# Node-degree and slot-index one-hot counting in the preparation phase: the high-part one-hots move from the Scalar engine to the Vector engine, in fp16 with a buffer twice as deep

A Trainium2 kernel in raw Bass, reviewed for correctness before it was run.

## The reference

~~~python
import numpy as np
import jax
import jax.numpy as jnp
def _softmax(x, axis=-1):
    return jax.nn.softmax(x, axis=axis)
def _gelu(x):
    return jax.nn.gelu(x, approximate=True)
def _silu(x):
    return jax.nn.silu(x)
def _sigmoid(x):
    return jax.nn.sigmoid(x)
def _layernorm(x, axis=-1, eps=1e-05):
    m = jnp.mean(x, axis=axis, keepdims=True)
    v = jnp.var(x, axis=axis, keepdims=True)
    return (x - m) / jnp.sqrt(v + eps)
def _scatter_add(tgt, idx, src, axis=0):
    return tgt.at[idx].add(src)
def _segment_sum(src, seg, n):
    return jax.ops.segment_sum(src, seg, n)
kernel_name = 'mk_gnn_resnorm_d2_gnn_r64_321876'
def setup_inputs(seed: int=0):
    np.random.seed(seed)
    _w = jnp.asarray
    def _rec_inputs():
        import jax
        import jax.numpy as jnp
        _gk = jax.random.key(seed)
        x = -0.000202 + 1 * jax.random.normal(jax.random.fold_in(_gk, 1), (50000, 128), jnp.float32)
        src = jax.random.randint(jax.random.fold_in(_gk, 2), (25000,), 0, 50000, jnp.int32)
        dst = jnp.minimum((50000 * jax.random.uniform(jax.random.fold_in(_gk, 3), (25000,)) ** 2.0).astype(jnp.int32), 49999)
        _o = jnp.argsort(dst, stable=True)
        src = src[_o]
        dst = dst[_o]
        edge_attr_32 = 0.000196303 + 1.00016 * jax.random.normal(jax.random.fold_in(_gk, 11), (25000, 32), jnp.float32)
        return (x, src, dst, edge_attr_32)
    x, src, dst, edge_attr_32 = _rec_inputs()
    def _L0_gnn_setup():
        import jax, jax.numpy as jnp
        import numpy as np
        N_NODES = 50000
        N_EDGES = 12500
        NINP = 128
        D2 = 2 * NINP
        EPS = 1e-12
        def _l2norm(x):
            n = jnp.sqrt(jnp.sum(x * x, axis=-1, keepdims=True))
            return x / jnp.maximum(n, EPS)
        def _gcn_conv(x, W, b, src, dst, dinv):
            h = x @ W
            norm = dinv[src] * dinv[dst]
            agg = jax.ops.segment_sum(h[src] * norm[:, None], dst, num_segments=x.shape[0])
            agg = agg + (dinv * dinv)[:, None] * h
            return agg + b
        key = jax.random.key(seed)
        ks = jax.random.split(key, 11)
        s1 = 1.0 / np.sqrt(NINP)
        s2 = 1.0 / np.sqrt(D2)
        return {'node_embedding': jax.random.normal(ks[0], (N_NODES, NINP), jnp.float32), 'edge_index': jax.random.randint(ks[1], (2, N_EDGES), 0, N_NODES, dtype=jnp.int64), 'W1': jax.random.normal(ks[2], (NINP, D2), jnp.float32) * s1, 'b1': jnp.zeros((D2,), jnp.float32), 'Wf1': jax.random.normal(ks[3], (D2, D2), jnp.float32) * s2, 'bf1': jnp.zeros((D2,), jnp.float32), 'Wf2': jax.random.normal(ks[4], (D2, D2), jnp.float32) * s2, 'bf2': jnp.zeros((D2,), jnp.float32), 'W2': jax.random.normal(ks[5], (D2, NINP), jnp.float32) * s2, 'b2': jnp.zeros((NINP,), jnp.float32)}
    _L0_gnn_all = _L0_gnn_setup()
    _L0_gnn_in = {k: v for k, v in _L0_gnn_all.items() if k in ('W1', 'b1', 'Wf1', 'bf1', 'Wf2', 'bf2', 'W2', 'b2')}
    del _L0_gnn_all
    def _L1_gnn_setup():
        import jax, jax.numpy as jnp
        import numpy as np
        N, E = (50000, 12500)
        D_IN, HID, H, C, E_DIM = (128, 128, 4, 32, 32)
        key = jax.random.key(seed)
        ks = jax.random.split(key, 16)
        def lin(k, fan_in, fan_out):
            return jax.random.normal(k, (fan_in, fan_out), jnp.float32) / np.sqrt(fan_in)
        return {'x': jax.random.normal(ks[0], (N, D_IN), jnp.float32), 'edge_index': jax.random.randint(ks[1], (2, E), 0, N, jnp.int32), 'edge_attr': jax.random.normal(ks[2], (E, E_DIM), jnp.float32), 'Wq': lin(ks[3], D_IN, HID), 'bq': jnp.zeros((HID,), jnp.float32), 'Wk': lin(ks[4], D_IN, HID), 'bk': jnp.zeros((HID,), jnp.float32), 'Wv': lin(ks[5], D_IN, HID), 'bv': jnp.zeros((HID,), jnp.float32), 'We': lin(ks[6], E_DIM, HID), 'Wskip': lin(ks[7], D_IN, HID), 'bskip': jnp.zeros((HID,), jnp.float32), 'W1': lin(ks[8], HID, HID), 'b1': jnp.zeros((HID,), jnp.float32), 'W2': lin(ks[9], HID, HID), 'b2': jnp.zeros((HID,), jnp.float32)}
    _L1_gnn_all = _L1_gnn_setup()
    _L1_gnn_in = {k: v for k, v in _L1_gnn_all.items() if k in ('Wq', 'bq', 'Wk', 'bk', 'Wv', 'bv', 'We', 'Wskip', 'bskip', 'W1', 'b1', 'W2', 'b2')}
    del _L1_gnn_all
    return {'x': x, 'src': src, 'dst': dst, 'edge_attr_32': edge_attr_32, 'L0_gnn_W1': _L0_gnn_in['W1'], 'L0_gnn_b1': _L0_gnn_in['b1'], 'L0_gnn_Wf1': _L0_gnn_in['Wf1'], 'L0_gnn_bf1': _L0_gnn_in['bf1'], 'L0_gnn_Wf2': _L0_gnn_in['Wf2'], 'L0_gnn_bf2': _L0_gnn_in['bf2'], 'L0_gnn_W2': _L0_gnn_in['W2'], 'L0_gnn_b2': _L0_gnn_in['b2'], 'L1_gnn_Wq': _L1_gnn_in['Wq'], 'L1_gnn_bq': _L1_gnn_in['bq'], 'L1_gnn_Wk': _L1_gnn_in['Wk'], 'L1_gnn_bk': _L1_gnn_in['bk'], 'L1_gnn_Wv': _L1_gnn_in['Wv'], 'L1_gnn_bv': _L1_gnn_in['bv'], 'L1_gnn_We': _L1_gnn_in['We'], 'L1_gnn_Wskip': _L1_gnn_in['Wskip'], 'L1_gnn_bskip': _L1_gnn_in['bskip'], 'L1_gnn_W1': _L1_gnn_in['W1'], 'L1_gnn_b1': _L1_gnn_in['b1'], 'L1_gnn_W2': _L1_gnn_in['W2'], 'L1_gnn_b2': _L1_gnn_in['b2']}
def reference(x, src, dst, edge_attr_32, L0_gnn_W1, L0_gnn_b1, L0_gnn_Wf1, L0_gnn_bf1, L0_gnn_Wf2, L0_gnn_bf2, L0_gnn_W2, L0_gnn_b2, L1_gnn_Wq, L1_gnn_bq, L1_gnn_Wk, L1_gnn_bk, L1_gnn_Wv, L1_gnn_bv, L1_gnn_We, L1_gnn_Wskip, L1_gnn_bskip, L1_gnn_W1, L1_gnn_b1, L1_gnn_W2, L1_gnn_b2):
    import jax
    import jax.numpy as jnp
    def _L0_gnn_ref(node_embedding, edge_index, W1, b1, Wf1, bf1, Wf2, bf2, W2, b2):
        import jax, jax.numpy as jnp
        import numpy as np
        N_NODES = 50000
        N_EDGES = 12500
        NINP = 128
        D2 = 2 * NINP
        EPS = 1e-12
        def _l2norm(x):
            n = jnp.sqrt(jnp.sum(x * x, axis=-1, keepdims=True))
            return x / jnp.maximum(n, EPS)
        def _gcn_conv(x, W, b, src, dst, dinv):
            h = x @ W
            norm = dinv[src] * dinv[dst]
            agg = jax.ops.segment_sum(h[src] * norm[:, None], dst, num_segments=x.shape[0])
            agg = agg + (dinv * dinv)[:, None] * h
            return agg + b
        src, dst = (edge_index[0], edge_index[1])
        n = node_embedding.shape[0]
        deg = jax.ops.segment_sum(jnp.ones(src.shape[0], node_embedding.dtype), dst, num_segments=n) + 1.0
        dinv = jax.lax.rsqrt(deg)
        x = _gcn_conv(node_embedding, W1, b1, src, dst, dinv)
        x = _l2norm(x)
        def f(z):
            z1 = _gcn_conv(z, Wf1, bf1, src, dst, dinv)
            z1 = _l2norm(z1)
            return _gcn_conv(z1, Wf2, bf2, src, dst, dinv) + z
        k1 = f(x)
        k2 = f(x + 0.5 * k1)
        k3 = f(x + 0.5 * k2)
        k4 = f(x + k3)
        x = x + (k1 + 2.0 * k2 + 2.0 * k3 + k4) / 6.0
        return _gcn_conv(x, W2, b2, src, dst, dinv)
    def _L1_gnn_ref(x, edge_index, edge_attr, Wq, bq, Wk, bk, Wv, bv, We, Wskip, bskip, W1, b1, W2, b2):
        import jax, jax.numpy as jnp
        import numpy as np
        N, E = (50000, 12500)
        D_IN, HID, H, C, E_DIM = (128, 128, 4, 32, 32)
        src, dst = (edge_index[0], edge_index[1])
        n = x.shape[0]
        q = (x @ Wq + bq).reshape(n, H, C)
        k = (x @ Wk + bk).reshape(n, H, C)
        v = (x @ Wv + bv).reshape(n, H, C)
        e = (edge_attr @ We).reshape(-1, H, C)
        kj = k[src] + e
        vj = v[src] + e
        alpha = jnp.einsum('ehc,ehc->eh', q[dst], kj) / np.sqrt(C)
        amax = jax.ops.segment_max(alpha, dst, num_segments=n)
        amax = jnp.where(jnp.isfinite(amax), amax, 0.0)
        ex = jnp.exp(alpha - amax[dst])
        denom = jax.ops.segment_sum(ex, dst, num_segments=n)
        alpha = ex / (denom[dst] + 1e-16)
        agg = jax.ops.segment_sum(vj * alpha[:, :, None], dst, num_segments=n)
        out = agg.reshape(n, HID) + (x @ Wskip + bskip)
        h = jax.nn.gelu(out @ W1 + b1, approximate=True)
        h = jax.nn.gelu(h @ W2 + b2, approximate=True)
        return out + h
    edge_index = jnp.stack([src, dst])
    x = _layernorm(x + _L0_gnn_ref(x, edge_index, L0_gnn_W1, L0_gnn_b1, L0_gnn_Wf1, L0_gnn_bf1, L0_gnn_Wf2, L0_gnn_bf2, L0_gnn_W2, L0_gnn_b2), axis=-1)
    x = _layernorm(x + _L1_gnn_ref(x, edge_index, edge_attr_32, L1_gnn_Wq, L1_gnn_bq, L1_gnn_Wk, L1_gnn_bk, L1_gnn_Wv, L1_gnn_bv, L1_gnn_We, L1_gnn_Wskip, L1_gnn_bskip, L1_gnn_W1, L1_gnn_b1, L1_gnn_W2, L1_gnn_b2), axis=-1)
    return x
_drawn_inputs = setup_inputs
def setup_inputs(seed=0):
    import zlib
    import numpy as np
    out = dict(_drawn_inputs(seed))
    spreads = {'L0_gnn_b1': (0.0, 0.364),
     'L0_gnn_bf1': (0.0, 0.1),
     'L0_gnn_bf2': (0.0, 0.1),
     'L0_gnn_b2': (0.0, 0.1),
     'L1_gnn_bq': (0.0, 0.731),
     'L1_gnn_bk': (0.0, 0.8),
     'L1_gnn_bv': (0.0, 0.1),
     'L1_gnn_bskip': (0.0, 0.1),
     'L1_gnn_b1': (0.0, 0.308),
     'L1_gnn_b2': (0.0, 0.1)}
    factors = {}
    for name, (base, spread) in spreads.items():
        noise = np.random.default_rng([zlib.crc32(name.encode()), seed]).standard_normal(out[name].shape)
        drawn = base * np.exp(spread * noise) if base else spread * noise
        out[name] = jnp.asarray(drawn.astype(out[name].dtype))
    for name, factor in factors.items():
        out[name] = (out[name] * factor).astype(out[name].dtype)
    return out
~~~

## The kernel before

This version passed the check below.

Parts that the change does not touch are left out, as marked.

~~~python
import concourse.bass as bass
from concourse import mybir
F32 = mybir.dt.float32
F32R = mybir.dt.float32r
BF16 = mybir.dt.bfloat16
I32 = mybir.dt.int32
ALU = mybir.AluOpType
ACT = mybir.ActivationFunctionType
AX = mybir.AxisListType
P = 128
NODES, EDGES = 50000, 25000
D, H2 = 128, 256
HEADS, HC, ED = 4, 32, 32
TE = -(-EDGES // P)
TL = -(-(-(-NODES // P) - TE) // 8) * 8
TN = TE + TL
SLOTS, NPAD = TE * P, TN * P
FILL = NPAD
XW = D + 2
NONE = 1 << 28
L2_EPS, LN_EPS, DEN_EPS = 1e-12, 1e-5, 1e-16
NEG = -3.0e38
RK = (0.5, 0.5, 1.0)
def skewed(eng, count, steps, ring=4, unrolled=False):
    most = max(lag for lag, _ in steps)
    head = -(-(most + ring) // ring) * ring
    turns = (count - head) // ring
    def turn(t, residue):
        for lag, body in steps:
            j = t - lag
            if not isinstance(j, int) or 0 <= j < count:
                body(j, (residue - lag) % ring)
    if unrolled or turns < 1:
        for t in range(count + most):
            turn(t, t % ring)
        return
    for t in range(head):
        turn(t, t % ring)
    end = head + ring * turns
    with eng.Fori(head, end - ring + 1, ring) as i:
        for c in range(ring):
            turn(i + c, c)
    for t in range(end, count + most):
        turn(t, t % ring)
def pool_wait(pool, sem, value, apart):
    pool.wait_ge(sem, value)
    if not isinstance(value, int):
        pool.sem_inc(apart, 1)
class Counts:
    def __init__(self):
        self.total = {}
    def phase(self, count, rates, ring=4):
        return Phase(self, count, rates, ring)
class Phase:
    def __init__(self, counts, count, rates, ring):
        self.counts, self.count, self.ring = counts, count, ring
        self.rate = {name: n for name, n in rates.items() if n}
        self.base = dict(counts.total)
        for name, n in self.rate.items():
            if name.endswith("*"):
                for s in range(ring):
                    uses = len(range(s, count, ring))
                    counts.total[name[:-1] + str(s)] = counts.total.get(name[:-1] + str(s), 0) + n * uses
            else:
# ... lines 65 to 68 left out
    def ring_at(self, name, j, s, back=0):
        rate = self.rate[name + "*"]
        return (j - s) * (rate // self.ring) + (self.base.get(name + str(s), 0) + rate * (1 - back))
    def end(self, name):
        return self.counts_at_end(name)
    def counts_at_end(self, name):
        return self.base.get(name, 0) + self.rate[name] * self.count
    def ring_end(self, name, s):
        return self.base.get(name + str(s), 0) + self.rate[name + "*"] * len(range(s, self.count, self.ring))
def staggered(eng, blocks, size, early, steps, unrolled=False):
    def there(b, q):
        return not isinstance(b, int) or (0 <= b < blocks if early[q] else 0 < b <= blocks)
    def turn(b, odd, q):
        for lag, body in steps:
# ... lines 83 to 90 left out
    end = 4 if unrolled else 4 + (blocks - 4) // 2 * 2
    if not unrolled:
        with eng.Fori(4, end - 1, 2) as b:
            for odd in range(2):
# ... lines 95 to 101 left out
class StaggerPhase:
# ... lines 103 to 106 left out
    def at(self, name, b, q, n=None):
        r = self.rates[name]
        own = r[q] if n is None else n
        late = sum(x for x, e in zip(r, self.early) if not e)
        if isinstance(b, int) and b == 0:
            return self.base.get(name, 0) + sum(x for x, e in zip(r[:q], self.early) if e) + own
        if isinstance(b, int) and b == self.blocks:
            before = sum(x for x, e in zip(r[:q], self.early) if not e)
        else:
            before = sum(r[:q])
        return b * sum(r) + (self.base.get(name, 0) - late + before + own)
    def back(self, b, q, n):
        size = len(self.early)
        if not isinstance(b, int):
            return (b, q - n) if q >= n else (b - 1, q - n + size)
        while n:
# ... lines 123 to 132 left out
def gnn_kernel(nc, a, out):
    tensors = {}
    def sb(name, shape, dt=F32):
        return nc.alloc_sbuf_tensor(name, list(shape), dt)
    def dram(name, shape, dt=F32):
        return nc.dram_tensor(name, list(shape), dt, kind="Internal").ap()
    class Sems(dict):
        def __missing__(self, name):
            self[name] = nc.alloc_semaphore(name)
            return self[name]
    S = Sems()
# ... lines 144 to 170 left out
    psum = [nc.alloc_psum_tensor(f"bank{i}", [P, 512], F32) for i in range(8)]
    from contextlib import ExitStack
    m = dict(locals(), **tensors)
    with ExitStack() as passing:
        def early(name, shape, dt=F32):
            m[name] = passing.enter_context(nc.sbuf_tensor(name, list(shape), dt))
        for name in ("own_row", "src_i", "dst_i", "zero_i", "free_i", "slot_id_i"):
            early(name, [P, TE], I32)
        early("node_pos", [P, TN], I32)
        for name, ks, width in (("w1", 1, H2), ("wf1", 2, H2), ("wf2", 2, H2), ("w2", 2, D)):
            early(name + "_hi", [P, ks, width], F32R)
            early(name + "_lo", [P, ks, width], F32R)
        early("ones_r", [P, P], F32R)
        early("bf2_parts", [P, H2], F32R)
        prepare(nc, a, S, counts, m)
        local_pass(nc, a, S, counts, m)
    with nc.sbuf_tensor("sums_all", [P, TE, P], F32) as sums_all:
        m["sums_all"] = sums_all
        coupled_stages(nc, a, S, counts, m)
        attention(nc, a, S, counts, m)
    return m
def prepare(nc, a, S, counts, m):
    ident, lead, carry, psum = m["ident"], m["lead"], m["carry"], m["psum"]
    from contextlib import ExitStack
    ctx = ExitStack()
    def sb(name, shape, dt=F32):
        return ctx.enter_context(nc.sbuf_tensor(name, list(shape), dt))
    with ctx:
        src_i, dst_i, free_i, slot_id_i = m["src_i"], m["dst_i"], m["free_i"], m["slot_id_i"]
        next_i = sb("next_i", [P, TE], I32)
        part_i = sb("part_i", [P, TE], I32)
        dst_f = sb("dst_f", [P, TE])
        next_f = sb("next_f", [P, TE])
        dst_hi = sb("dst_hi", [P, TE])
        dst_lo = sb("dst_lo", [P, TE])
        lead_tile = sb("lead_tile", [P, TE])
        lead_part = sb("lead_part", [P, TE])
        follow = sb("follow", [P, TE])
        cols = sb("cols", [P, TN])
        part = sb("part", [P, 1])
        zeros = sb("zeros", [P, XW])
        ones = sb("ones", [P, P])
        up = sb("up", [P, P])
        down = sb("down", [P, P])
        above = sb("above", [P, P])
        hot_hi = sb("hot_hi", [P, 4, TN], BF16)
        hot_lo = sb("hot_lo", [P, 4, 3, P], BF16)
        away = sb("away", [P, 4, TN])
        minus_hi = sb("minus_hi", [P, TE])
        rows_i = sb("rows_i", [P, 4, 4 * P], I32)
        rows_f = sb("rows_f", [P, 4, 4 * P])
        sums = sb("sums", [P, 4, 4, P])
        deg = sb("deg", [P, TN])
        slot = sb("slot", [P, TN])
        alone = sb("alone", [P, TN])
        rank = sb("rank", [P, TN])
        tmp = sb("tmp", [P, TN])
        tmp2 = sb("tmp2", [P, TN])
        scan = sb("scan", [P, TN])
        pos_f = sb("pos_f", [P, TN])
        node_f = sb("node_f", [P, TN])
        node_dinv = sb("node_dinv", [P, TN])
        fill_rank = sb("fill_rank", [P, TE])
        slot_id = sb("slot_id", [P, TE])
        pos_rows = sb("pos_rows", [P, 4, P], I32)
        hot_deg, hot_tile, hot_part = psum[0], psum[1], psum[2]
        turns = TE // 4
        ph = counts.phase(turns, {"away": 1, "hot_high": 4, "hot": 4, "counted": 4}, ring=2)
        NV = [0]
        with nc.Block() as block:
            @block.sync
            def _(sp):
                sp.dma_start(dst_i[:], a["dst"]).then_inc(S["edges_in"], 16)
                sp.dma_start(next_i[:], a["dst_next"]).then_inc(S["edges_in"], 16)
                sp.dma_start(src_i[:], a["src"]).then_inc(S["edges_in"], 16)
                sp.wait_ge(S["zeros"], 2)
                for lo in (FILL, 0):
                    sp.dma_start(m["x_tab"][lo:lo + SLOTS, :].rearrange("(p n) c -> p n c", p=P),
                                 zeros[:].unsqueeze(1).to_broadcast([P, TE, XW])).then_inc(S["cleared"], 16)
                sp.dma_start(m["free_tab"].rearrange("(p n) c -> p (n c)", p=P), m["zero_i"][:]
                             ).then_inc(S["cleared"], 16)
                sp.wait_ge(S["cleared"], 48)
            @block.gpsimd
            def _(pool):
                nc.gpsimd.memset(zeros[:], 0.0).then_inc(S["zeros"], 1)
                nc.gpsimd.memset(m["zero_i"][:], 0).then_inc(S["zeros"], 1)
                nc.gpsimd.memset(ones[:], 1.0).then_inc(S["filled"], 1)
                nc.gpsimd.memset(ident[:], 0.0).then_inc(S["filled"], 1)
                nc.gpsimd.iota(cols[:], [[1, TN]], base=0, channel_multiplier=0,
                               allow_small_or_imprecise_dtypes=True).then_inc(S["masks"], 1)
                nc.gpsimd.iota(part[:], [[0, 1]], base=0, channel_multiplier=1,
                               allow_small_or_imprecise_dtypes=True).then_inc(S["masks"], 1)
                nc.gpsimd.iota(node_f[:], [[P, TN]], base=0, channel_multiplier=1,
                               allow_small_or_imprecise_dtypes=True).then_inc(S["masks"], 1)
                pool.wait_ge(S["filled"], 2)
                nc.gpsimd.affine_select(ident[:], ident[:], [[-1, P]], ALU.not_equal, 1.0, base=0,
                                        channel_multiplier=1).then_inc(S["masks"], 1)
                nc.gpsimd.affine_select(up[:], ones[:], [[1, P]], ALU.is_ge, 0.0, base=0,
                                        channel_multiplier=-1).then_inc(S["masks"], 1)
                nc.gpsimd.affine_select(down[:], ones[:], [[-1, P]], ALU.is_ge, 0.0, base=0,
                                        channel_multiplier=1).then_inc(S["masks"], 1)
                nc.gpsimd.affine_select(above[:], ones[:], [[1, P]], ALU.is_ge, 0.0, base=-1,
                                        channel_multiplier=-1).then_inc(S["masks"], 1)
            @block.scalar
            def _(act):
                act.wait_ge(S["masks"], 7)
                act.wait_ge(S["dst_split"], 1)
                def high(j, s):
                    if not isinstance(j, int) or j >= 1:
                        act.wait_ge(S["hot_high"], ph.at("hot_high", j - 1))
                    for i in range(4):
                        last = nc.scalar.activation(away[:, i, :], cols[:], ACT.Square,
                                                    bias=minus_hi[:, bass.ds(j * 4 + i, 1)])
                    last.then_inc(S["away"], 1)
                    act.wait_ge(S["away"], ph.at("away", j))
                    for i in range(4):
                        if not isinstance(j, int) or j >= 1:
                            act.wait_ge(S["counted"], ph.at("counted", j - 1, i + 1))
                        nc.scalar.activation(hot_hi[:, i, :], away[:, i, :], ACT.Relu, scale=-1.0, bias=ones[:, 0:1]
                                             ).then_inc(S["hot_high"], 1)
                skewed(act, turns, [(0, high), (1, lambda j, s: None)], ring=2)
            @block.vector
            def _(dve):
                def link(ins):
                    NV[0] += 1
                    ins.then_inc(S["linked"], 1)
                    dve.wait_ge(S["linked"], NV[0])
                dve.wait_ge(S["edges_in"], 48)
                dve.wait_ge(S["masks"], 7)
                v = nc.vector
                v.tensor_copy(dst_f[:], dst_i[:])
                v.tensor_scalar(part_i[:], dst_i[:], 7, None, ALU.logical_shift_right)
                link(v.tensor_copy(next_f[:], next_i[:]))
                v.tensor_tensor(lead[:], dst_f[:], next_f[:], ALU.not_equal)
                link(v.tensor_copy(dst_hi[:], part_i[:]))
                v.tensor_scalar(minus_hi[:], dst_hi[:], -1.0, None, ALU.mult)
                link(v.tensor_scalar(part_i[:], dst_i[:], P - 1, None, ALU.bitwise_and))
                v.tensor_copy(dst_lo[:], part_i[:]).then_inc(S["dst_split"], 1)
                v.tensor_tensor(lead_tile[:], lead[:], cols[:, 0:TE], ALU.mult)
                v.tensor_scalar(lead_part[:], lead[:], part[:, 0:1], None, ALU.mult)
                v.tensor_scalar(follow[:], lead[:], -1.0, 1.0, ALU.mult, ALU.add)
                link(v.memset(carry[:], 0.0))
                link(v.tensor_tensor(carry[:, 1:TE], dst_f[:, 1:TE], dst_f[:, 0:TE - 1], ALU.is_equal))
                cv = carry[:].rearrange("p (t i) -> p t i", i=2)
                link(v.tensor_scalar(cv[:, :, 0], cv[:, :, 0], ident[:, 0:1], None, ALU.mult))
                link(v.tensor_scalar(cv[:, :, 1], cv[:, :, 1], ident[:, P - 1:P], None, ALU.mult))
                def hots(j, s):
                    for i in range(4):
                        if not isinstance(j, int) or j >= 1:
                            dve.wait_ge(S["counted"], ph.at("counted", j - 1, i + 1))
                        t = bass.ds(j * 4 + i, 1)
                        v.tensor_scalar(hot_lo[:, i, 0, :], cols[:, 0:P], dst_lo[:, t], None, ALU.is_equal)
                        v.tensor_scalar(hot_lo[:, i, 1, :], cols[:, 0:P], dst_lo[:, t], lead_tile[:, t],
                                        ALU.is_equal, ALU.mult)
                        v.tensor_scalar(hot_lo[:, i, 2, :], cols[:, 0:P], dst_lo[:, t], lead_part[:, t],
                                        ALU.is_equal, ALU.mult).then_inc(S["hot"], 1)
                skewed(dve, turns, [(0, hots), (1, lambda j, s: None)], ring=2)
            @block.tensor
            def _(pe):
                def count(j, s):
                    for i in range(4):
                        pe.wait_ge(S["hot_high"], ph.at("hot_high", j, i + 1))
                        pe.wait_ge(S["hot"], ph.at("hot", j, i + 1))
                        first = isinstance(j, int) and j == 0 and i == 0
                        last_ = isinstance(j, int) and j == turns - 1 and i == 3
                        for k in range(3):
                            last = nc.tensor.matmul(psum[k][:, 0:TN], hot_lo[:, i, k, :], hot_hi[:, i, :],
                                                    start=first, stop=last_)
                        last.then_inc(S["counted"], 1)
                skewed(pe, turns, [(0, count), (1, lambda j, s: None)], ring=2)
        with nc.Block() as block:
            @block.vector
            def _(dve):
                v = nc.vector
                def link(ins):
                    NV[0] += 1
                    ins.then_inc(S["linked"], 1)
                    dve.wait_ge(S["linked"], NV[0])
                v.tensor_copy(deg[:], hot_deg[:, 0:TN])
                v.tensor_copy(tmp[:], hot_part[:, 0:TN])
                link(v.tensor_scalar(slot[:], hot_tile[:, 0:TN], float(P), None, ALU.mult))
                link(v.tensor_tensor(slot[:], slot[:], tmp[:], ALU.add))
                link(v.tensor_scalar(alone[:], deg[:], 0.0, None, ALU.is_equal))
                link(v.tensor_scalar(node_dinv[:], deg[:], 1.0, None, ALU.add))
                v.tensor_copy(tmp[:], tmp[:]).then_inc(S["alone"], 1)
                def prefix(vec, width, name, total_psum, within_psum, res):
                    dve.wait_ge(S[name], 1)
                    link(v.memset(tmp2[:], 0.0))
                    link(v.tensor_copy(tmp[:, 0:width], total_psum[:, 0:width]))
                    link(v.tensor_tensor_scan(scan[:, 0:width], tmp[:, 0:width], tmp2[:, 0:width], 0.0,
                                              ALU.add, ALU.add))
                    link(v.tensor_tensor(res[:], within_psum[:, 0:width], scan[:, 0:width], ALU.add))
                    link(v.tensor_tensor(res[:], res[:], tmp[:, 0:width], ALU.subtract))
                prefix(follow, TE, "free_sums", psum[3], psum[4], fill_rank)
                link(v.tensor_scalar(slot_id[:], cols[:, 0:TE], float(P), part[:, 0:1], ALU.mult, ALU.add))
                link(v.tensor_copy(slot_id_i[:], slot_id[:]))
                link(v.tensor_scalar(tmp[:, 0:TE], fill_rank[:], float(FILL), None, ALU.add))
                link(v.tensor_tensor(tmp[:, 0:TE], tmp[:, 0:TE], slot_id[:], ALU.subtract))
                link(v.tensor_tensor(tmp[:, 0:TE], tmp[:, 0:TE], follow[:], ALU.mult))
                link(v.tensor_tensor(tmp[:, 0:TE], tmp[:, 0:TE], slot_id[:], ALU.add))
                link(v.tensor_copy(m["own_row"][:], tmp[:, 0:TE]))
                link(v.tensor_scalar(tmp[:, 0:TE], lead[:], float(NONE), None, ALU.mult))
                link(v.tensor_tensor(tmp[:, 0:TE], tmp[:, 0:TE], fill_rank[:], ALU.add))
                link(v.tensor_copy(free_i[:], tmp[:, 0:TE]))
                prefix(alone, TN, "alone_sums", psum[5], psum[6], rank)
                link(v.tensor_scalar(tmp[:, 0:1], scan[:, TN - 1:TN], float(-TL * P), None, ALU.add))
                link(v.tensor_scalar(tmp2[:], rank[:], tmp[:, 0:1], None, ALU.is_lt))
                link(v.tensor_scalar(tmp[:, 1:2], tmp[:, 0:1], -1.0, float(SLOTS), ALU.mult, ALU.add))
                link(v.tensor_scalar(tmp[:, 2:3], tmp[:, 1:2], -1.0, float(FILL), ALU.mult, ALU.add))
                link(v.tensor_scalar(tmp2[:], tmp2[:], tmp[:, 2:3], tmp[:, 1:2], ALU.mult, ALU.add))
                link(v.tensor_tensor(tmp2[:], tmp2[:], rank[:], ALU.add))
                link(v.tensor_tensor(tmp2[:], tmp2[:], alone[:], ALU.mult))
# ... lines 383 to 399 left out
            def _(pe):
                nc.tensor.matmul(psum[3][:, 0:TE], ones[:], follow[:], start=True, stop=True)
                nc.tensor.matmul(psum[4][:, 0:TE], above[:], follow[:], start=True, stop=True
                                 ).then_inc(S["free_sums"], 1)
                pe.wait_ge(S["alone"], 1)
                nc.tensor.matmul(psum[5][:, 0:TN], ones[:], alone[:], start=True, stop=True)
                nc.tensor.matmul(psum[6][:, 0:TN], above[:], alone[:], start=True, stop=True
                                 ).then_inc(S["alone_sums"], 1)
# ... lines 408 to 420 left out
        stage_pos = sb("stage_pos", [P, 4, 4], I32)
        turns = TN // 4
        px = counts.phase(turns, {"own_in*": 16, "x_row": 1, "x_row_pos": 1, "scattered*": 64})
        builds = TE // 4
        pb = counts.phase(builds, {"sums_in*": 16, "row_floats": 1, "sums_built": 1, "stored*": 16})
        with nc.Block() as block:
            @block.sync
            def _(sp):
                def load(j, s):
                    if not isinstance(j, int) or j >= 4:
                        sp.wait_ge(S["scattered%d" % s], px.ring_at("scattered", j, s, back=1))
                    sp.dma_start(x_in[:, s, :, 0:D], a["x"].rearrange("(t p) c -> p t c", p=P)[:, bass.ds(j * 4, 4), :]
                                 ).then_inc(S["own_in%d" % s], 16)
                def rows(j, s):
                    if isinstance(j, int) and j >= builds:
                        return
                    if not isinstance(j, int) or j >= 4:
                        sp.wait_ge(S["row_floats"], pb.at("row_floats", j - 4))
                    sp.dma_start(rows_i[:, s, :], a["dst_rows"][bass.ds(j * (4 * P), 4 * P)].partition_broadcast(P)
                                 ).then_inc(S["sums_in%d" % s], 16)
                def store(j, s):
                    sp.wait_ge(S["sums_built"], pb.at("sums_built", j))
                    sp.dma_start(m["sum_tab"][bass.ds(j * 4, 4), :, :].rearrange("t p f -> p t f"),
                                 sums[:, s, :, :]).then_inc(S["stored%d" % s], 16)
                skewed(sp, builds, [(0, load), (0, rows), (3, store)])
                for j in range(builds, turns):
                    load(j, j % 4)
                for s in range(4):
                    sp.wait_ge(S["stored%d" % s], pb.ring_end("stored", s))
            @block.vector
            def _(dve):
                v = nc.vector
                def fill(j, s):
                    if not isinstance(j, int) or j >= 4:
                        dve.wait_ge(S["scattered%d" % s], px.ring_at("scattered", j, s, back=1))
                    nc.vector.tensor_copy(stage_pos[:, s, :], m["node_pos"][:, bass.ds(j * 4, 4)])
                    nc.vector.tensor_copy(x_in[:, s, :, D], node_f[:, bass.ds(j * 4, 4)])
                    nc.vector.tensor_copy(x_in[:, s, :, D + 1], node_dinv[:, bass.ds(j * 4, 4)]
                                          ).then_inc(S["x_row"], 1)
                def floats(j, s):
                    dve.wait_ge(S["sums_in%d" % s], pb.ring_at("sums_in", j, s))
                    if not isinstance(j, int) or j >= 4:
                        dve.wait_ge(S["stored%d" % s], pb.ring_at("stored", j, s, back=1))
                    v.tensor_copy(rows_f[:, s, :], rows_i[:, s, :]).then_inc(S["row_floats"], 1)
                    dve.wait_ge(S["row_floats"], pb.at("row_floats", j))
                    for i in range(4):
                        last = v.scalar_tensor_tensor(sums[:, s, i, :], rows_f[:, s, i * P:(i + 1) * P],
                                                      dst_f[:, bass.ds(j * 4 + i, 1)], (up, down)[i % 2][:],
                                                      ALU.is_equal, ALU.mult)
                    last.then_inc(S["sums_built"], 1)
                skewed(dve, builds, [(0, fill), (2, floats)])
                for j in range(builds, turns):
                    fill(j, j % 4)
            @block.gpsimd
            def _(pool):
                def scatter(j, s):
                    pool_wait(pool, S["x_row"], px.at("x_row", j), S["apart"])
                    pool_wait(pool, S["own_in%d" % s], px.ring_at("own_in", j, s), S["apart"])
                    for i in range(4):
                        pool.indirect_dma_start(
                            out=m["x_tab"], out_offset=bass.IndirectOffsetOnAxis(ap=stage_pos[:, s, i:i + 1], axis=0),
                            in_=x_in[:, s, i, :], in_offset=None).then_inc(S["scattered%d" % s], 16)
                skewed(pool, turns, [(0, scatter)])
                for s in range(4):
                    pool.wait_ge(S["scattered%d" % s], px.ring_end("scattered", s))
# ... lines 486 to 524 left out
def split_weights(nc, a, S, m):
    parts = [("w1", 1, H2, "L0_gnn_W1"), ("wf1", 2, H2, "L0_gnn_Wf1"), ("wf2", 2, H2, "L0_gnn_Wf2"),
             ("w2", 2, D, "L0_gnn_W2")]
    with nc.sbuf_tensor("b_rest", [P, H2], F32) as b_rest, nc.sbuf_tensor("not_one", [P, 1], F32) as not_one:
        with nc.Block() as block:
# ... lines 530 to 547 left out
            def _(dve):
# ... lines 549 to 566 left out
                nc.vector.scalar_tensor_tensor(m["bf2_parts"][:], m["bf2_parts"][:].bitcast(F32), m["ident"][:, 0:1],
                                               b_rest[:], ALU.mult, ALU.add)
def product(nc, out, hi, lo, w_hi, w_lo, ks, bias=None):
    n, last = 0, None
    for x, w in ((hi, w_hi), (hi, w_lo), (lo, w_hi)):
        for k in range(ks):
            last = nc.tensor.matmul(out, x(k), w[:, k, :], start=(n == 0), stop=(n == 3 * ks - 1 and not bias))
            n += 1
    if bias:
        last = nc.tensor.matmul(out, bias[0][:], bias[1][:], start=False, stop=True)
    return last
def full_product(nc, out, x, w, ks, bias=None):
    for k in range(ks):
        last = nc.tensor.matmul(out, x(k), w[:, k, :], start=(k == 0), stop=(k == ks - 1 and not bias))
    if bias:
        last = nc.tensor.matmul(out, bias[0], bias[1], start=False, stop=True)
    return last
def local_pass(nc, a, S, counts, m):
    from contextlib import ExitStack
    ctx = ExitStack()
    def sb(name, shape, dt=F32):
        return ctx.enter_context(nc.sbuf_tensor(name, list(shape), dt))
    G, C = 4, 10
    R = 2 * G
    Q = G * C
# ... lines 592 to 599 left out
    with ctx:
# ... lines 601 to 632 left out
        rates = {
            "turned": one, "high": one, "low": one, "product": one, "taken": one,
            "rest_set": [[0, 0, 0, 0, 1, 0, 1, 0, 3, 1][layer[q]] for q in range(Q)],
            "rest_begun": [1 if layer[q] in (2, 8) else 0 for q in range(Q)],
# ... lines 637 to 657 left out
        def slot_two_back(b, q, c):
            blk = block_of(b, q)
            if isinstance(blk, int) and blk < 2:
                return None
            at = c % (C // 2) * R + group[q] * 2 + (1 if c >= C // 2 else 0)
# ... lines 663 to 666 left out
        def bank(b, q):
            return (q // 2 if isinstance(b, int) and b in (0, blocks) else q) % 4
        own_slots = [2, 6, 12, 16, 22, 26, 32, 36]
        def tiles(b, q):
            return bass.ds((block_of(b, q) * G + group[q]) * 2 + TE, 2)
        with nc.Block() as block:
            @block.gpsimd
            def _(pool):
                tables = edge_tables(nc, S, m, pool)
                def invert(b, q, odd):
# ... lines 677 to 685 left out
                    if rooted[q]:
                        pool.wait_ge(S["clamped"], ph.at("clamped", b, q))
                        nc.gpsimd.tensor_tensor(inv[:, h, :], ss[:, h, :], neg_half[:], ALU.pow
                                                ).then_inc(S["inverted"], 1)
                    if q not in own_slots:
                        next(tables, None)
                def gather_own(b, q, odd):
                    if q not in own_slots:
                        return
                    k = own_slots.index(q)
# ... lines 696 to 710 left out
            def _(sp):
# ... lines 712 to 734 left out
                def store_own(b, q, odd):
                    if q not in own_slots:
                        return
                    k = own_slots.index(q)
                    if isinstance(b, int) and b * 8 + k >= TE:
                        return
                    sp.wait_ge(S[f"xo_in{k % 4}"], b * 32 + 16 * (k // 4 + 1))
                    sp.dma_start(m["xo_tab"].rearrange("(t p) c -> p t c", p=P)[:, bass.ds(b * 8 + k, 1), :],
                                 xo[:, k % 4:k % 4 + 1, :]).then_inc(S[f"xo_out{k % 4}"], 16)
                staggered(sp, blocks, Q, early, [(0, load), (3, load_again), (14, store_own), (16, store)])
# ... lines 745 to 752 left out
            def _(pe):
# ... lines 754 to 768 left out
                def multiply(b, q, odd):
                    c, n = layer[q], bank(b, q)
                    pe.wait_ge(S["high"], ph.at("high", b, q))
                    pe.wait_ge(S["low"], ph.at("low", b, q))
                    prev = ph.back(b, q, 4)
# ... lines 774 to 777 left out
                    for i in range(2):
                        last = product(nc, psum[4 + n][:, i * width:(i + 1) * width],
                                       lambda k: x_hi[:, n, k, i * P:(i + 1) * P],
                                       lambda k: x_lo[:, n, k, i * P:(i + 1) * P],
                                       m[w + "_hi"], m[w + "_lo"], ks,
# ... lines 783 to 786 left out
            def _(act):
                def high(b, q, odd):
                    n = H2 if layer[q] == 0 else 2 * H2
                    k = bank(b, q)
# ... lines 791 to 794 left out
                    nc.scalar.activation(x_hi[:, k].rearrange("p k n -> p (k n)")[:, 0:n], psum[k][:, 0:n],
                                         ACT.Copy).then_inc(S["high"], 1)
                def begin_rest(b, q, odd):
                    c, h = layer[q], odd * G + group[q]
# ... lines 799 to 807 left out
                    nc.scalar.activation(rest[:, h, :, :], z[0][:, h, :, :], ACT.Copy, scale=1.5 if c == 2 else -1 / 3
                                         ).then_inc(S["rest_begun"], 1)
                def scale(b, q, odd):
                    if not normed[q]:
                        return
# ... lines 813 to 829 left out
            def _(dve):
# ... lines 831 to 839 left out
                def low(b, q, odd):
                    n = H2 if layer[q] == 0 else 2 * H2
                    k = bank(b, q)
                    dve.wait_ge(S["high"], ph.at("high", b, q))
                    v.tensor_tensor(x_lo[:, k].rearrange("p k n -> p (k n)")[:, 0:n], psum[k][:, 0:n],
                                    x_hi[:, k].rearrange("p k n -> p (k n)")[:, 0:n].bitcast(F32),
                                    ALU.subtract).then_inc(S["low"], 1)
                def bias(name, width):
                    return m[name][:].unsqueeze(1).to_broadcast([P, 2, width])
                def add_rest(b, q, odd):
# ... lines 850 to 906 left out
def coupled_stages(nc, a, S, counts, m):
    from contextlib import ExitStack
    ctx = ExitStack()
    def sb(name, shape, dt=F32):
        t = ctx.enter_context(nc.sbuf_tensor(name, list(shape), dt))
# ... lines 912 to 943 left out
def coupled_stage(nc, S, counts, m, kind, r, source, target, others):
# ... lines 945 to 980 left out
    with nc.Block() as block:
# ... lines 982 to 1079 left out
        def _(act):
# ... lines 1081 to 1095 left out
            def normalise(j, s):
# ... lines 1097 to 1100 left out
                last.then_inc(S["done"], 1)
            def scale(j, s):
                act.wait_ge(S["inverted"], ph.at("inverted", j))
                for i in range(2):
# ... lines 1105 to 1115 left out
            def begin_rest(j, s):
# ... lines 1117 to 1119 left out
                nc.scalar.activation(rest[:, s % 2, :, :], zs[len(others) - 1][:, s, :, :], ACT.Copy,
                                     scale=1.5 if r == 0 else -1 / 3).then_inc(S["rest_begun"], 1)
            def store(j, s):
                act.wait_ge(S[done], ph.at(done, j))
# ... lines 1124 to 1286 left out
def attention(nc, a, S, counts, m):
    from contextlib import ExitStack
    ctx = ExitStack()
    def sb(name, shape, dt=F32):
        t = ctx.enter_context(nc.sbuf_tensor(name, list(shape), dt))
# ... lines 1292 to 1305 left out
def scores(nc, a, S, counts, m):
    from contextlib import ExitStack
    ctx = ExitStack()
    def sb(name, shape, dt=F32):
        return ctx.enter_context(nc.sbuf_tensor(name, list(shape), dt))
# ... lines 1311 to 1317 left out
    with ctx:
        rows = sb("a_rows", [P, 4, 4, D])
        K = 3 * ED + 2
# ... lines 1321 to 1337 left out
        with nc.Block() as block:
            @block.sync
            def _(sp):
# ... lines 1341 to 1354 left out
                def load(j, s):
                    if past(j, 4):
                        sp.wait_ge(S["edge_low"], ph.at("edge_low", j - 4))
                    for part in range(3):
                        sp.dma_start(edge[part * ED:(part + 1) * ED, s, :],
                                     a["edge_attr"][0:ED, bass.ds(j * (2 * P), 2 * P)]).then_inc(S[f"own_in{s}"], 16)
                def store(j, s):
                    sp.wait_ge(S["values"], ph.at("values", j))
# ... lines 1363 to 1497 left out
def shares_and_finish(nc, a, S, counts, m):
    from contextlib import ExitStack
    ctx = ExitStack()
    def sb(name, shape, dt=F32):
        return ctx.enter_context(nc.sbuf_tensor(name, list(shape), dt))
    far, pairs, half = TL // 2, TE // 2, TE // 2
    BEGIN, BEHIND = 18, 10
# ... lines 1505 to 1533 left out
    with ctx:
# ... lines 1535 to 1564 left out
        with nc.Block() as block:
# ... lines 1566 to 1721 left out
            def _(act):
# ... lines 1723 to 1736 left out
                def skip_(j):
# ... lines 1738 to 1740 left out
                    nc.scalar.activation(skip[:, j % 4, :], psum[3][:, 0:2 * P], ACT.Identity,
                                         bias=m["b_skip"][:]).then_inc(S["skip_set"], 1)
                def up_(j):
                    act.wait_ge(S["up"], fp.at("up", j))
                    if j >= 2:
                        act.wait_ge(S["down"], fp.at("down", j - 2))
                    nc.scalar.activation(up[:, j % 2, :], psum[4][:, 0:2 * P], ACT.Gelu_apprx_tanh,
                                         bias=m["b_up"][:]).then_inc(S["up_set"], 1)
                def down_(j):
                    act.wait_ge(S["down"], fp.at("down", j))
                    if j >= 2:
                        act.wait_ge(S["sum"], fp.at("sum", j - 2))
                    nc.scalar.activation(down[:, j % 2, :], psum[5][:, 0:2 * P], ACT.Gelu_apprx_tanh,
                                         bias=m["b_down"][:]).then_inc(S["down_set"], 1)
                in_turns(total, [(0, each, copy), (1, 1, line_copy), (1, each, skip_), (2, each, up_), (3, each, down_),
                                 (18, 1, weight)])
            @block.vector
            def _(dve):
# ... lines 1759 to 1903 left out
                def scale_both(j):
                    if j % 2:
                        scale(j - 1)
                        scale(j)
                def scale(j):
                    s = j % 4
                    dve.wait_ge(S["inverse"], fp.at("inverse", j | 1))
# ... lines 1911 to 1920 left out
def kernel(**inputs):
# ... lines 1922 to 1945 left out
    a = {n[3:]: nc.dram_tensor(n, v.shape, mybir.dt.from_np(v.dtype), kind="ExternalInput").ap()
         for n, v in arrays.items()}
    out = nc.dram_tensor("out_dram", [NODES, D], F32, kind="ExternalOutput").ap()
# ... lines 1949 to 1952 left out
~~~

## The change

The preparation phase counts edges per node, and finds each node's slot tile and slot partition, by multiplying one-hot matrices of the low seven bits and the high bits of `dst`. The change drops the Scalar engine's two-pass one-hot (`Square`, then `Relu` of one minus the square) and builds `hot_hi` with a single Vector `is_equal` against an fp16 copy of the column numbers. The one-hots become fp16, so column numbers up to 395 and tile numbers up to 195 stay exact while every operand streamed by the Vector engine is 16-bit. The buffers grow from four entries to eight, so the Vector engine may run two turns ahead of the matmuls.

~~~diff
--- before.py
+++ after.py
@@ -1,9 +1,9 @@
 import concourse.bass as bass
 from concourse import mybir
 F32 = mybir.dt.float32
 F32R = mybir.dt.float32r
-BF16 = mybir.dt.bfloat16
+F16 = mybir.dt.float16
 I32 = mybir.dt.int32
 ALU = mybir.AluOpType
 ACT = mybir.ActivationFunctionType
 AX = mybir.AxisListType
@@ -212,12 +212,11 @@
         ones = sb("ones", [P, P])
         up = sb("up", [P, P])
         down = sb("down", [P, P])
         above = sb("above", [P, P])
-        hot_hi = sb("hot_hi", [P, 4, TN], BF16)
-        hot_lo = sb("hot_lo", [P, 4, 3, P], BF16)
-        away = sb("away", [P, 4, TN])
-        minus_hi = sb("minus_hi", [P, TE])
+        hot_hi = sb("hot_hi", [P, 8, TN], F16)
+        hot_lo = sb("hot_lo", [P, 8, 3, P], F16)
+        cols_h = sb("cols_h", [P, TN], F16)
         rows_i = sb("rows_i", [P, 4, 4 * P], I32)
         rows_f = sb("rows_f", [P, 4, 4 * P])
         sums = sb("sums", [P, 4, 4, P])
         deg = sb("deg", [P, TN])
@@ -234,9 +233,9 @@
         slot_id = sb("slot_id", [P, TE])
         pos_rows = sb("pos_rows", [P, 4, P], I32)
         hot_deg, hot_tile, hot_part = psum[0], psum[1], psum[2]
         turns = TE // 4
-        ph = counts.phase(turns, {"away": 1, "hot_high": 4, "hot": 4, "counted": 4}, ring=2)
+        ph = counts.phase(turns, {"hot": 4, "counted": 4}, ring=2)
         NV = [0]
         with nc.Block() as block:
             @block.sync
             def _(sp):
@@ -270,26 +269,8 @@
                 nc.gpsimd.affine_select(down[:], ones[:], [[-1, P]], ALU.is_ge, 0.0, base=0,
                                         channel_multiplier=1).then_inc(S["masks"], 1)
                 nc.gpsimd.affine_select(above[:], ones[:], [[1, P]], ALU.is_ge, 0.0, base=-1,
                                         channel_multiplier=-1).then_inc(S["masks"], 1)
-            @block.scalar
-            def _(act):
-                act.wait_ge(S["masks"], 7)
-                act.wait_ge(S["dst_split"], 1)
-                def high(j, s):
-                    if not isinstance(j, int) or j >= 1:
-                        act.wait_ge(S["hot_high"], ph.at("hot_high", j - 1))
-                    for i in range(4):
-                        last = nc.scalar.activation(away[:, i, :], cols[:], ACT.Square,
-                                                    bias=minus_hi[:, bass.ds(j * 4 + i, 1)])
-                    last.then_inc(S["away"], 1)
-                    act.wait_ge(S["away"], ph.at("away", j))
-                    for i in range(4):
-                        if not isinstance(j, int) or j >= 1:
-                            act.wait_ge(S["counted"], ph.at("counted", j - 1, i + 1))
-                        nc.scalar.activation(hot_hi[:, i, :], away[:, i, :], ACT.Relu, scale=-1.0, bias=ones[:, 0:1]
-                                             ).then_inc(S["hot_high"], 1)
-                skewed(act, turns, [(0, high), (1, lambda j, s: None)], ring=2)
             @block.vector
             def _(dve):
                 def link(ins):
                     NV[0] += 1
@@ -302,11 +283,11 @@
                 v.tensor_scalar(part_i[:], dst_i[:], 7, None, ALU.logical_shift_right)
                 link(v.tensor_copy(next_f[:], next_i[:]))
                 v.tensor_tensor(lead[:], dst_f[:], next_f[:], ALU.not_equal)
                 link(v.tensor_copy(dst_hi[:], part_i[:]))
-                v.tensor_scalar(minus_hi[:], dst_hi[:], -1.0, None, ALU.mult)
+                v.tensor_copy(cols_h[:], cols[:])
                 link(v.tensor_scalar(part_i[:], dst_i[:], P - 1, None, ALU.bitwise_and))
-                v.tensor_copy(dst_lo[:], part_i[:]).then_inc(S["dst_split"], 1)
+                v.tensor_copy(dst_lo[:], part_i[:])
                 v.tensor_tensor(lead_tile[:], lead[:], cols[:, 0:TE], ALU.mult)
                 v.tensor_scalar(lead_part[:], lead[:], part[:, 0:1], None, ALU.mult)
                 v.tensor_scalar(follow[:], lead[:], -1.0, 1.0, ALU.mult, ALU.add)
                 link(v.memset(carry[:], 0.0))
@@ -315,27 +296,29 @@
                 link(v.tensor_scalar(cv[:, :, 0], cv[:, :, 0], ident[:, 0:1], None, ALU.mult))
                 link(v.tensor_scalar(cv[:, :, 1], cv[:, :, 1], ident[:, P - 1:P], None, ALU.mult))
                 def hots(j, s):
                     for i in range(4):
-                        if not isinstance(j, int) or j >= 1:
-                            dve.wait_ge(S["counted"], ph.at("counted", j - 1, i + 1))
+                        b = 4 * s + i
+                        if not isinstance(j, int) or j >= 2:
+                            dve.wait_ge(S["counted"], ph.at("counted", j - 2, i + 1))
                         t = bass.ds(j * 4 + i, 1)
-                        v.tensor_scalar(hot_lo[:, i, 0, :], cols[:, 0:P], dst_lo[:, t], None, ALU.is_equal)
-                        v.tensor_scalar(hot_lo[:, i, 1, :], cols[:, 0:P], dst_lo[:, t], lead_tile[:, t],
+                        v.tensor_scalar(hot_hi[:, b, :], cols_h[:], dst_hi[:, t], None, ALU.is_equal)
+                        v.tensor_scalar(hot_lo[:, b, 0, :], cols_h[:, 0:P], dst_lo[:, t], None, ALU.is_equal)
+                        v.tensor_scalar(hot_lo[:, b, 1, :], cols_h[:, 0:P], dst_lo[:, t], lead_tile[:, t],
                                         ALU.is_equal, ALU.mult)
-                        v.tensor_scalar(hot_lo[:, i, 2, :], cols[:, 0:P], dst_lo[:, t], lead_part[:, t],
+                        v.tensor_scalar(hot_lo[:, b, 2, :], cols_h[:, 0:P], dst_lo[:, t], lead_part[:, t],
                                         ALU.is_equal, ALU.mult).then_inc(S["hot"], 1)
                 skewed(dve, turns, [(0, hots), (1, lambda j, s: None)], ring=2)
             @block.tensor
             def _(pe):
                 def count(j, s):
                     for i in range(4):
-                        pe.wait_ge(S["hot_high"], ph.at("hot_high", j, i + 1))
+                        b = 4 * s + i
                         pe.wait_ge(S["hot"], ph.at("hot", j, i + 1))
                         first = isinstance(j, int) and j == 0 and i == 0
                         last_ = isinstance(j, int) and j == turns - 1 and i == 3
                         for k in range(3):
-                            last = nc.tensor.matmul(psum[k][:, 0:TN], hot_lo[:, i, k, :], hot_hi[:, i, :],
+                            last = nc.tensor.matmul(psum[k][:, 0:TN], hot_lo[:, b, k, :], hot_hi[:, b, :],
                                                     start=first, stop=last_)
                         last.then_inc(S["counted"], 1)
                 skewed(pe, turns, [(0, count), (1, lambda j, s: None)], ring=2)
         with nc.Block() as block:
~~~

## The check

The check is the build for the chip, then a run in the instruction-level simulator with its race detector on. The run must end, and the outputs must be finite and agree with the reference within bounds. The ways it can end:

A. it passes
B. a data race: two accesses to the same memory (SBUF, PSUM or DRAM) that nothing orders, a PSUM bank conflict among them
C. a semaphore race: a wait that different increments can meet, or an increment or clear that is not ordered with a wait and can change what the wait sees
D. deadlock or hang: instructions wait on each other for ever, whether the build finds the cycle, the simulator stops, or the run times out
E. NaN or inf turns up in an output or on the way
F. wrong values: finite, but they differ from the reference by more than the check allows
G. a read of memory that was never written or still holds another tile's data, or an access out of bounds
H. the build refuses the kernel: no space, an operand or instruction that the hardware rules do not allow, or a check of the builder such as low-precision accumulation
I. the chip stops the program with an error

## The review, before the run

Sizes: TE = 196, TL = 200, TN = 396, and `turns` = 49. With `ring=2` and a largest lag of 1, `skewed` gives head = 4. The dynamic loop covers t = 4 to 47 in 22 trips, and t = 48 runs as a plain integer.

**Reuse of `hot_hi` and `hot_lo` (the riskiest place).** The slot is `b = 4 * s + i`, with s the residue of t modulo 2. The head gives s = 0, 1, 0, 1. The loop starts at an even t with step 2, so c equals the parity. The tail t = 48 gives s = 0. Vector and PE use the same `skewed` arguments and therefore the same slot. The previous user of slot b is turn j-2 at the same i. Vector waits for `ph.at("counted", j - 2, i + 1)`, which is 4(j-2)+i+1, exactly the increment on the last of the three matmuls that read that slot. For j = 0 and 1 the eight slots are fresh, and the guard `j >= 2` skips the wait. From j = 4 in the loop the wait is always emitted. Safe.

**One-hots to PE.** Four Vector writes precede one `.then_inc(S["hot"], 1)` on the last of them. PE waits for 4j+i+1. `hot_hi` is written first of the four on the same in-order engine, so this increment covers it just as it already covered `hot_lo` entries 0 and 1. Dropping `hot_high` loses nothing.

**Counts.** `hot` and `counted` each rise by 196, matching the rates `{"hot": 4, "counted": 4}`. Each has a single incrementing engine. `away`, `hot_high` and `dst_split` lose their increments and their waits together in the code shown.

**Deadlock.** Vector at j needs PE at j-2, and PE at j needs Vector at j. There is no cycle.

**Vector read-after-write.** The VectorE page of the Trainium skill says that program order alone does not protect a read after a write on that engine.
- `dst_hi` is written by a `link`ed copy.
- `cols_h` is written before `link(v.tensor_scalar(part_i...))`.
- `dst_lo`, `lead_tile` and `lead_part` are written before `link(v.memset(carry...))`.
- All of these links come before `hots`.
- `part_i` is rewritten only after the `link`ed copy that read it.
- `cols` comes from GpSimd and is covered by `dve.wait_ge(S["masks"], 7)`.

**PSUM.** The three groups keep banks 0, 1 and 2. `start` is set only at j = 0, i = 0, and `stop` at j = 48, i = 3, which is reached with an integer j. N = 396 fits one bank. The next block's reads of `hot_deg` rely on the end of the block, as before. Taking the Scalar section out of this block is no new pattern, since the later block that scatters into `x_tab` has none either.

**Numerics.** fp16 is exact for integers to 2048. The largest values are 395 in `cols_h`, 195 in `lead_tile` and 127 in `lead_part`. PSUM sums in fp32. For integers, relu(1-(c-d)²) equals `is_equal`. A padding destination outside the columns matches nothing under either form.

**Operand rules.** The pointer scalars stay fp32 while the stream is fp16. The VectorE page allows a pointer scalar of its own dtype, and the two in one instruction agree. Both matmul operands are fp16. All accesses start at partition 0, and offsets are multiples of 2 bytes (792·b for `hot_hi`).

**Space.** Before: 3168 + 3072 + 6336 + 784 = 13360 bytes per partition. After: 6336 + 6144 + 792 = 13272. It fits.

**Uninitialised reads.** Each slot is written in full, 396 and 3×128 elements, before PE reads it.

**Least trust.** The pairing of `b = 4 * s + i` with the `j - 2` wait deserves the least trust, since one turn's error there would be a race. It works out. A smaller residue is a use of `BF16`, `minus_hi` or `dst_split` in lines not shown.

Chances: A 93%, B 2%, C 0.5%, D 0.5%, E 0.5%, F 1%, G 0.5%, H 2%, I 0%.

Forecast: A

## The result

The version passed the check. It also gave the right result on a Trainium2 chip.

## Which parts matter

Each of these was run through the same check:

- the change without its part at lines 319 to 325 (from `if not isinstance(j, int) or j >= 1:`) of the kernel before: read memory that it had not written, or went out of bounds ("RuntimeError: Attempt to read data for sbuf tensor hot_hi (id: 56) accessed memory that's uninitialized")

## Why

The version passed the check and gave the right result on a Trainium2 chip. One run with a part left out is shown. The rest is read from the code.

**Who writes `hot_hi`.** With the Scalar section gone, the only writer is `v.tensor_scalar(hot_hi[:, b, :], cols_h[:], dst_hi[:, t], None, ALU.is_equal)`. The run that kept the old Vector lines at that place stopped with "Attempt to read data for sbuf tensor hot_hi (id: 56) accessed memory that's uninitialized". Deleting the Scalar writer is therefore not sound without a new writer, which here is the Vector write. The old `hot` wait covers that write, because the increment sits on the last of four Vector instructions and `hot_hi` is the first of them.

**Slot reuse.** There are 49 turns and eight slots, and `b = 4 * s + i`.
- `skewed` runs t = 0 to 3 as integers, then 22 trips of two turns for t = 4 to 47, then t = 48 as an integer (t = 49 follows and runs the empty lag step alone).
- The loop starts at an even t with step 2, so s is the parity of j throughout.
- Turns 0 and 1 fill all eight slots, and turn 2 is the first to reuse one.
- From there `dve.wait_ge(S["counted"], ph.at("counted", j - 2, i + 1))` waits for the last matmul that read slot b.

Both engines compute b from the same `skewed` arguments. Two slips would break this. Leaving the buffers at four slots, indexed by i, with the j - 2 wait would let turn 1 overwrite what the matmuls of turn 0 may still read. Leaving `hot_hi[:, i, :]` on the PE side would make odd turns read the even turns' slots. Neither was run. Keeping the j - 1 wait would only have been stricter.

**Operands of the new compare.** `cols_h` is copied before `link(v.tensor_scalar(part_i[:], ...))`, and `dst_hi` is itself written under `link`. Vector waits for both links before `hots` begins. The former `dst_split` increment served only the Scalar engine in the printed code.

**Numerics.** The compare now streams a 16-bit copy of the column numbers, which reach 395. fp16 holds integers exactly to 2048. bf16 holds them only to 256, so a bf16 `cols_h` would merge neighbouring columns above that and count wrong (not run). The values in `hot_lo` reach 195 and 127, and PSUM accumulates in fp32. For integers, `is_equal` gives the same 0 or 1 as Relu of one minus the square.

**PSUM.** Banks 0 to 2, the `start` and `stop` trips and the width of 396 are unchanged.

**Not settled.** The body of `Phase.at` is among the lines left out, so the exact count 4j + i + 1 is inferred from its use in the earlier version, which passed. The run with the part left out went back to the j - 1 wait and the fp32 `cols`, but it also lost the `hot_hi` write and stopped on that. No run varied the j - 2 wait or the dtype by itself, so what is said of them is reasoned, not tested. No timing is shown.

## On a chip

The chip run settles the result for this version: it was right on a Trainium2. The Trainium skill's page on VectorE says that an unsynchronised read after a write on that engine can return stale data on silicon, and the `link` waits before `hots` keep the new compare clear of that. Whether the deeper buffer and the 16-bit streams save time rests on nothing shown.

## The review in hindsight

The review was right. The deciding step was working out the loop's shape (head 4, 22 trips, tail t = 48), which fixed s as the parity of j on both engines, and then matching `b = 4 * s + i` with the j - 2 wait and its guard. It also saw that `hot_hi` is covered by the existing `hot` increment, and the run with the Vector part left out agrees that the writer of `hot_hi` lives there.

One step is thinner than it reads. "which is 4(j-2)+i+1, exactly the increment on the last of the three matmuls" takes the meaning of `ph.at` as given, though its body is not printed. The old kernel used the same call with the same rates for `counted` and passed, which supports it. On numerics the review said why fp16 is exact, but not that the old bf16 would no longer have served once `cols_h` became a 16-bit stream.

## What to carry to other kernels

When a producer moves from one engine to another, check that the new engine writes every slot the consumer reads and that the consumer's remaining wait covers that write. The run without the new write stopped on a read of unwritten memory. When a ring is deepened, check together the slot index on both sides, the distance of the reuse wait, the guard for the first turns and the parity at which the loop starts.
